# A change to a kernel

A Trainium2 kernel in raw Bass. Each change is traced through the code before it is run; then its result is given, and at the end why.

## The inputs

From the reference program:

~~~python
kernel_name = 'mk_gnn_resnorm_d2_gnn_r8_d9c200'
~~~

The reference program's inputs, by name, type and shape:

~~~text
x: float32 [1250, 768]
src: int32 [40000]
dst: int32 [40000]
L0_gnn_norm_g: float32 [768]
L0_gnn_norm_b: float32 [768]
L0_gnn_W1: float32 [768, 768]
L0_gnn_a_src1: float32 [4, 192]
L0_gnn_a_dst1: float32 [4, 192]
L0_gnn_b1: float32 [768]
L0_gnn_W2: float32 [768, 192]
L0_gnn_a_src2: float32 [2, 96]
L0_gnn_a_dst2: float32 [2, 96]
L0_gnn_b2: float32 [192]
L0_gnn_Wu: float32 [960, 768]
L0_gnn_bu: float32 [768]
L1_gnn_W1: float32 [768, 768]
L1_gnn_b1: float32 [768]
L1_gnn_W2: float32 [768, 768]
L1_gnn_b2: float32 [768]
~~~

## The kernel

This version passes the check below. Parts that the changes do not touch are left out, as marked.

~~~python
import numpy as np
from contextlib import ExitStack
import concourse.bass as bass
from concourse import mybir
F32, BF16 = mybir.dt.float32, mybir.dt.bfloat16
F16, F32R = mybir.dt.float16, mybir.dt.float32r
I32, U32, U16, I16 = mybir.dt.int32, mybir.dt.uint32, mybir.dt.uint16, mybir.dt.int16
ALU, ACT, AX = mybir.AluOpType, mybir.ActivationFunctionType, mybir.AxisListType
P = 128
N, E, D = 1250, 40000, 768
T = -(-N // P)
NP = T * P
NR = N - (T - 1) * P
KD = D // P
H1, C1 = 4, 192
H2, C2 = 2, 96
O2 = H2 * C2
HC = 96
NJ = D // HC
GW = C1 + 2
W = 32
NW = NP // W
WPT = P // W
WC = T * W
CH = -(-E // P)
UC = 2
USHIFT = UC.bit_length() - 1
PR = UC // 2
assert T * NP < 2 ** 15
UN = -(-CH // UC)
EC = 320
assert UN * UC <= EC
EG = -(-CH // P)
RING = 4
UW = 4
assert WPT * UW % RING == 0
HALF = D // 2
YA = 8
GA = 4
NYB = 3
EXACT = 4096
EPS = 1e-5
SLOPE = 0.2
NA = 6
EARLY = 2
LATE = 4
AHEAD = 5
PIECES = [(0, 512), (512, 1024), (1024, NP)]
VLO = 64
VR = VLO + H1 * T
SRC1 = 3 * H1
SRC2 = SRC1 + 6
BIG = 1e6
HUGE = 3e38
FAR = 1e30
X2 = 5
LAG = 2
A_BANKS = [(2, 3, 4), (6, 7, 4), (0, 1, 5), (2, 3, 4), (6, 7, 0), (1, 5, 2)]
B_BANKS = [(0, 1, 2), (3, 4, 5), (6, 7, 0), (1, 2, 3), (4, 5, 6), (7, 0, 1)]
H_RING = (3, 4, 6, 7)
F_RING = (2, 3, 4, 5)
assert T % 2 == 0 and PIECES[2][0] == YA * P
def build(nc, t_in, out):
    ctx = ExitStack()
    with ctx:
        base = -(-nc.sbuf_base // 64) * 64
        def at(name, shape, dt, offset):
            return nc.alloc_sbuf_tensor_at(name, shape, dt, offset=base + offset)
        R_X = 0
        R_CT = R_X + T * D * 4
        R_MASK = R_CT + T * NP * 2
        R_SPARE = R_MASK + T * NP * 2
        R_G = R_MASK + T * D * 4
        R_BIG = R_G + T * H1 * (C1 + 1) * 4
        R_WP = R_BIG + T * NP * 4
        R_T1 = R_WP + KD * H1 * GW * 4
        R_SM = R_T1 + 15616
        END = nc.sbuf_usable_end - base
# ... lines 79 to 114 left out
        y32 = at("y32", [P, T, D], F32, R_G)
        xTd = at("xTd", [P, 2, KD, P], F32, R_T1)
        wux = at("wux", [P, KD, D], F32, R_BIG)
        w1T = at("w1T", [HC, NJ, D], F32, R_BIG + KD * D * 4)
        ctmp = at("ctmp", [P, 2, T, P], F32, R_BIG + 18432)
        xT = at("xT", [P, 2, KD, P], F32, R_BIG + 28672)
# ... lines 121 to 130 left out
        ct32 = at("ct32", [P, T, NP], F32, R_BIG)
        wp = at("wp", [P, KD, H1, GW], F32, R_WP)
        wux2 = at("wux2", [P, KD, D], F32, R_WP)
        wuo = at("wuo", [P, H2, D], F32, R_WP)
        b2b = at("b2b", [P, O2], F32, R_T1 + 7776)
        a2b = at("a2b", [P, 2, O2], F32, R_T1 + 8544)
        ssB_a = at("ssB_a", [P, H1 - 1, NP], F32, R_WP)
        ssB_d = at("ssB_d", [P, NP], F32, R_G)
        scrap1 = at("scrap1", [P, NP], BF16, R_WP + 15360)
        scrap1b = at("scrap1b", [P, NP], BF16, R_T1 + 7680)
        scrap2b = at("scrap2b", [P, NP], BF16, R_G + 14400)
        uRow = at("uRow", [VR, P], F32R, R_T1 + 12800)
        uLine = at("uLine", [2 * T, P], F32, R_T1 + 12800)
        o2T = at("o2T", [P, 2, H2, P], F32, R_WP + 9472)
        gw1hi_b = at("gw1hi_b", [P, KD - GA, D], F32R, R_WP + 11520)
        gw2 = at("gw2", [P, KD, D], F32, R_WP)
        gw2lo = at("gw2lo", [P, KD, D], F32R, R_WP)
        ohs_abc = at("ohs_abc", [P, 3, PR, P, 2], BF16, R_T1)
        xohs = at("xohs", [P, 2, PR, P, 2], BF16, R_T1 + 3072)
        ohd_ab = at("ohd_ab", [P, 2, PR, WC, 2], BF16, R_T1 + 5120)
        xohd = at("xohd", [P, 2, PR, WC, 2], BF16, R_T1 + 10240)
        ohd_d = at("ohd_d", [P, PR, WC, 2], BF16, R_MASK + (T - 1) * NP * 2)
        vkey1 = at("vkey1", [P, WC, 2], I16, R_T1 + 7680)
        vkey2 = at("vkey2", [P, WC, 2], I16, R_T1 + 8960)
        vkey3 = at("vkey3", [P, WC, 2], I16, R_T1 + 1536)
        sRow = at("sRow", [VR, P], F32R, R_T1 + 12288)
        h2x = at("h2x", [P, T, H2, C2 + 1], F32, R_T1)
        gb1b = at("gb1b", [P, D], F32, R_T1 + 6144)
        hpre = at("hpre", [P, 2, HALF], F32, R_T1 + 9216)
        ybuf = at("ybuf", [P, NYB, D], F32, R_T1 + 6144)
        cur = [R_SM]
        def small(name, shape, dt):
            size = int(np.prod(shape[1:])) * (2 if dt in (BF16, F16, I16, U16) else 4)
            o = cur[0]
            cur[0] += -(-size // 32) * 32
            assert cur[0] <= END, (name, cur[0], END)
            return at(name, shape, dt, o)
# ... lines 168 to 209 left out
        ps = ctx.enter_context(nc.psum_tensor("ps", [P, 8, 512], F32))
        def sem(name):
            return ctx.enter_context(nc.semaphore(name))
# ... lines 213 to 219 left out
        l2_in, wux2_in, wuo_in = sem("l2_in"), sem("wux2_in"), sem("wuo_in")
# ... lines 221 to 244 left out
        svec_hi = sem("svec_hi")
        tp_ps, tp_out = sem("tp_ps"), sem("tp_out")
        cp_ps, cp_deg = sem("cp_ps"), sem("cp_deg")
        dn_ps = sem("dn_ps")
        dn_out, x_added = sem("dn_out"), sem("x_added")
        att_pre, att_exp, att_ready, att_used = sem("att_pre"), sem("att_exp"), sem("att_ready"), sem("att_used")
        vec_ready, row_ps, row_out = sem("vec_ready"), sem("row_ps"), sem("row_out")
        bc_ps, bc_out, mx_done = sem("bc_ps"), sem("bc_out"), sem("mx_done")
        acc_ps, acc_out = sem("acc_ps"), sem("acc_out")
        terms_ready, sums_out = sem("terms_ready"), sem("sums_out")
        stage2_done = sem("stage2_done")
        o2t_ps, o2t_out, o_ps, o_out = sem("o2t_ps"), sem("o2t_out"), sem("o_ps"), sem("o_out")
        xv_ready, xsd_ready, x1_ready = sem("xv_ready"), sem("xsd_ready"), sem("x1_ready")
        zhi_out, zlo_out = sem("zhi_out"), sem("zlo_out")
        a_ps, ahi_out, alo_out = sem("a_ps"), sem("ahi_out"), sem("alo_out")
        b_ps, bhi_out, blo_out = sem("b_ps"), sem("bhi_out"), sem("blo_out")
        ones_row = sem("ones_row")
        deg_ready, sq_ready, dinv_ready = sem("deg_ready"), sem("sq_ready"), sem("dinv_ready")
        dmax_ready, dmax_ps, wide_ready = sem("dmax_ready"), sem("dmax_ps"), sem("wide_ready")
        ct32_ready = sem("ct32_ready")
        h_ps, h_pre, h_relu, h_out, hlo_out = sem("h_ps"), sem("h_pre"), sem("h_relu"), sem("h_out"), sem("hlo_out")
        gw1_hi, gw1_lo, gw2_hi, gw2_lo = sem("gw1_hi"), sem("gw1_lo"), sem("gw2_hi"), sem("gw2_lo")
        f_ps, f_out, fv_ready, fsd_ready, f_ready = sem("f_ps"), sem("f_out"), sem("fv_ready"), sem("fsd_ready"), sem("f_ready")
        stored = [sem(f"stored{k}") for k in range(NYB)]
        u_dram = nc.dram_tensor("u_dram", (H1, 2 * NP), F32).ap()
        u_written, u_in = sem("u_written"), sem("u_in")
        def chain(eng, own):
            count = [0]
            def step(ins):
                count[0] += 1
                ins.then_inc(own, 1)
                eng.wait_ge(own, count[0])
            return step
        def window_range(eng, w, *which):
            lim = {0: (0, NW * UN - 1), 1: (1, NW * UN), 2: (0, UN - UW - 1)}
            return [nc.values_load(rngrow[0:1, bass.ds(4 * w + k, 1)], engines=(eng.engine,), min_val=lim[k][0],
                                   max_val=lim[k][1], skip_runtime_bounds_check_because="clamped when the ranges are made")
                    for k in which]
        def ring_src(slot):
            return ohs_abc[:, slot, :, :, :] if slot < 3 else ohs_d[:, :, :, :]
        def ring_dst(slot):
            return ohd_ab[:, slot, :, :, :] if slot < 2 else ohd_c[:, :, :, :] if slot == 2 else ohd_d[:, :, :, :]
        def ylo(q, c0, c1):
            return ylo_a[:, q, c0:c1] if q < YA else ylo_b[:, q - YA, c0:c1]
        def gw1hi(c, c0, c1):
            return gw1hi_a[:, c, c0:c1] if c < GA else gw1hi_b[:, c - GA, c0:c1]
        def u_pieces(hp):
            return SRC1 if hp == 0 else SRC2 + 6 + 6 * (hp - H1)
        def src_row(hp):
            return ([ssB_a[:, h, :] for h in range(H1 - 1)] + [ssB_b[:, :], ssB_c[:, :], ssB_d[:, :]])[hp]
        def acc_bank(hp, b):
            return (0, 1, 2, 3, 4, 6, 7)[(5 * hp + b) % 7] if hp < H1 else b
        def att_place(n):
            return (n + NA - EARLY) % NA
        def a_place(f, k):
            c0, c1 = PIECES[k]
            first = 256 if (f, k) == (1, 2) else 0
            return ps[:, A_BANKS[f][k], first:first + c1 - c0]
        def b_place(f, k):
            c0, c1 = PIECES[k]
            return ps[:, B_BANKS[f][k], 0:c1 - c0]
        def freed(banks, n, bank):
            before = [m for m in range(n) if banks[m // 3][m % 3] == bank]
            return before[-1] + 1 if before else 0
        def lo_rows(k, f):
            c0, c1 = PIECES[k]
            a0, a1 = c0 // P, c1 // P
            return (ylo_a[:, a0:a1] if a0 < YA else ylo_b[:, a0 - YA:a1 - YA])[:, :, f * P:(f + 1) * P]
        def xt_bank(q, k):
            return (0, 7)[k] if q in (X2, X2 + 1) else 2 + k
        def xu_bank(q, k):
            return (0, 7)[k] if q == X2 else k
        def wide_counts(eng):
            eng.wait_ge(wide_ready, 1)
            return nc.values_load(wide[0:1, 0:1], engines=(eng.engine,), min_val=0, max_val=1,
                                  skip_runtime_bounds_check_because="the result of a comparison")
        block = ctx.enter_context(nc.Block())
        @block.sync
        def _(sp):
            for k in range(2):
                sp.dma_start(w1[:, :, k * HALF:(k + 1) * HALF], t_in["L0_gnn_W1"][:, k * HALF:(k + 1) * HALF].rearrange("(k p) n -> p k n", p=P)).then_inc(w1_in[k], 16)
            for k, nm in enumerate(("L0_gnn_norm_g", "L0_gnn_norm_b")):
                sp.dma_start(grows[k * KD:(k + 1) * KD, :], t_in[nm].rearrange("(k p) -> k p", p=P)).then_inc(vecs_in, 16)
            for k, nm in enumerate(("L0_gnn_a_src1", "L0_gnn_a_dst1")):
                sp.dma_start(arows[k * NJ:(k + 1) * NJ, :], t_in[nm].rearrange("h (j p) -> (h j) p", p=HC)).then_inc(vecs_in, 16)
            sp.dma_start(arows[2 * NJ:3 * NJ, :], t_in["L0_gnn_b1"].rearrange("(j p) -> j p", p=HC)).then_inc(vecs_in, 16)
            sp.wait_ge(pad_set, 1)
            full = E // P - (EG - 1) * P
            for k, a in enumerate((t_in["src"], t_in["dst"])):
                sp.dma_start(edges[:, 0:EG - 1, k, :], a[0:(EG - 1) * P * P].rearrange("(g r e) -> r g e", g=EG - 1, e=P)).then_inc(edges_in, 16)
                sp.dma_start(edges[0:full, EG - 1, k, :], a[(EG - 1) * P * P:(EG - 1) * P * P + full * P].rearrange("(r e) -> r e", e=P)).then_inc(edges_in, 16)
                sp.dma_start(edges[full:full + 1, EG - 1, k, 0:E % P], a[E - E % P:E].rearrange("(r e) -> r e", r=1)).then_inc(edges_in, 16)
            sp.dma_start(w2x[:, :, 0:C1], t_in["L0_gnn_W2"].rearrange("(j p) n -> p j n", p=HC)).then_inc(w2_in, 16)
            xin = t_in["x"]
            sp.dma_start(xs[:, 0:T - 1, :], xin[0:(T - 1) * P, :].rearrange("(t p) n -> p t n", p=P)).then_inc(x_in, 16)
            sp.wait_ge(pad_set, 2)
            sp.dma_start(xs[0:NR, T - 1, :], xin[(T - 1) * P:N, :]).then_inc(x_in, 16)
            sp.dma_start(wux[:, :, :], t_in["L0_gnn_Wu"][0:D, :].rearrange("(k p) n -> p k n", p=P)).then_inc(wux_in, 16)
            sp.wait_ge(rng_ready, 1)
            sp.dma_start(rngrow[0:1, :], rngi[:, :]).then_inc(rng_row_in, 16)
            for hp in range(1, H1):
                sp.wait_ge(row_out, 2 + hp)
                sp.dma_start(u_dram[hp, :].rearrange("(r p) -> r p", p=P), uLine[:, :]).then_inc(u_written, 16)
                sp.wait_ge(u_written, 16 * hp)
                if hp > 1:
                    sp.wait_ge(att_pre, T * (hp - 1))
                sp.dma_start(uB[:, hp % 2, :, :].rearrange("p a n -> p (a n)"), u_dram[hp:hp + 1, :].to_broadcast([P, 2 * NP])).then_inc(u_in, 16)
                if hp == 1:
                    sp.wait_ge(mx_done, H1 * T)
                    sp.dma_start(b2b[:, :], t_in["L0_gnn_b2"].rearrange("(a n) -> a n", a=1).to_broadcast([P, O2])).then_inc(l2_in, 16)
                    for k, nm in enumerate(("L0_gnn_a_src2", "L0_gnn_a_dst2")):
                        sp.dma_start(a2b[:, k, :], t_in[nm].rearrange("(a h) c -> a (h c)", a=1).to_broadcast([P, O2])).then_inc(l2_in, 16)
                    sp.dma_start(wux2[:, :, :], t_in["L0_gnn_Wu"][0:D, :].rearrange("(k p) n -> p k n", p=P)).then_inc(wux2_in, 16)
            sp.wait_ge(row_out, 2 + H1 + H2)
            sp.dma_start(u_dram[0, :].rearrange("(r p) -> r p", p=P), uLine[:, :]).then_inc(u_written, 16)
            sp.wait_ge(u_written, 16 * H1)
            sp.wait_ge(att_pre, T * H1)
            sp.dma_start(uB[:, (H1 + 1) % 2, :, :].rearrange("p a n -> p (a n)"), u_dram[0:1, :].to_broadcast([P, 2 * NP])).then_inc(u_in, 16)
            sp.wait_ge(mx_done, (H1 + H2) * T)
            sp.dma_start(gw1[:, :, :], t_in["L1_gnn_W1"].rearrange("(k p) n -> p k n", p=P)).then_inc(gw1_in, 16)
            sp.wait_ge(dn_ps, 4 * T)
            sp.dma_start(wuo[0:HC, :, :], t_in["L0_gnn_Wu"][D:D + O2, :].rearrange("(o p) n -> p o n", p=HC)).then_inc(wuo_in, 16)
            sp.dma_start(wuo[HC:HC + 1, 1, :], t_in["L0_gnn_bu"].rearrange("(a n) -> a n", a=1)).then_inc(wuo_in, 16)
            sp.wait_ge(acc_out, 5 * (H1 + H2))
            sp.dma_start(gb1b[:, :], t_in["L1_gnn_b1"].rearrange("(a n) -> a n", a=1).to_broadcast([P, D])).then_inc(gcn_in, 16)
            sp.dma_start(gb2b[:, :], t_in["L1_gnn_b2"].rearrange("(a n) -> a n", a=1).to_broadcast([P, D])).then_inc(gcn_in, 16)
            sp.wait_ge(h_ps, 2 * T)
            sp.dma_start(gw2[:, :, :], t_in["L1_gnn_W2"].rearrange("(k p) n -> p k n", p=P)).then_inc(gw2_in, 16)
            for q in range(T):
                sp.wait_ge(f_ready, q + 1)
                rows = P if q < T - 1 else NR
                sp.dma_start(out[q * P:q * P + rows, :], ybuf[0:rows, q % NYB, :]).then_inc(stored[q % NYB], 16)
            for k in range(NYB):
                sp.wait_ge(stored[k], 16 * len(range(k, T, NYB)))
        @block.gpsimd
        def _(pool):
            step = chain(pool, pool_own)
            pool.memset(edges[:, EG - 1, :, :], -1).then_inc(pad_set, 1)
            pool.wait_ge(pad_set, 1)
            pool.memset(xs[96:P, T - 1, :], 0.0).then_inc(pad_set, 1)
            pool.wait_ge(pad_set, 2)
            io = dict(allow_small_or_imprecise_dtypes=True)
            for m in (identf, identb):
                step(pool.memset(m[:, :], 0.0))
                step(pool.affine_select(out=m[:, :], in_=m[:, :], compare_op=ALU.not_equal, fill=1.0, base=0, pattern=[[-1, P]], channel_multiplier=1))
                if m is identf:
                    pool.sem_inc(ident_ready, 1)
            step(pool.memset(tri[:, :], 1.0))
            step(pool.affine_select(out=tri[:, :], in_=tri[:, :], compare_op=ALU.is_gt, fill=0.0, base=0, pattern=[[1, NW]], channel_multiplier=-1))
            step(pool.iota(chunkno[:, :], pattern=[[1, EG * P]], base=0, channel_multiplier=0, **io))
            step(pool.iota(wlim[:, :], pattern=[[W - 1, 2]], base=0, channel_multiplier=W, **io))
            step(pool.memset(ones[:, :], 1.0))
            step(pool.memset(epsc[:, :], EPS))
            step(pool.memset(farc[:, :], FAR))
            step(pool.iota(vkey[:, :, :], pattern=[[NP, T], [1, W], [0, 2]], base=0, channel_multiplier=0, **io))
            step(pool.iota(iota[:, :, :], pattern=[[1, P], [0, 2]], base=0, channel_multiplier=0, **io))
            pool.iota(wcol[:, :], pattern=[[W, NW]], base=0, channel_multiplier=0, **io).then_inc(const_a, 1)
            pool.wait_ge(const_a, 1)
            for w, table in enumerate((vkey1, vkey2, vkey3)):
                pool.iota(table[:, :, :], pattern=[[NP, T], [1, W], [0, 2]], base=W * (w + 1), channel_multiplier=0, **io).then_inc(vkeys_set, 1)
            for wu, loaded in ((wux, wux_in), (wux2, wux2_in)):
                pool.wait_ge(loaded, 16)
                for k in range(KD):
                    block_k = wu[:, k, k * P:(k + 1) * P]
                    pool.tensor_tensor(block_k, block_k, identf[:, :], ALU.add).then_inc(wu_plus, 1)
            pool.wait_ge(dn_ps, 4 * T)
            pool.memset(o2T[HC:HC + 1, :, 1, :], 1.0).then_inc(ones_row, 1)
        @block.vector
        def _(v):
            step = chain(v, v_own)
            S, Dn = edges[:, :, 0, :], edges[:, :, 1, :]
            v.wait_ge(const_a, 1)
            v.wait_ge(edges_in, 96)
            v.tensor_scalar(shi[:, :, :], S, 7, None, ALU.arith_shift_right)
            v.tensor_scalar(slo[:, :, :], S, P - 1, None, ALU.bitwise_and)
            v.tensor_reduce(dminmax[:, 0, :], Dn, AX.X, ALU.max)
            step(v.tensor_reduce(dminmax[:, 1, :], Dn.bitcast(U32), AX.X, ALU.min))
            v.scalar_tensor_tensor(shir[:, :, :], shi[:, :, :], float(NP), Dn, ALU.mult, ALU.add)
            v.tensor_copy(slor[:, :, :], slo[:, :, :])
# ... lines 424 to 447 left out
            def moments(q0, q1):
                for q in range(q0, q1):
                    for k in range(2):
                        last = v.bn_stats(stats[:, q, k, :], xs[:, q, k * HALF:(k + 1) * HALF])
                last.then_inc(stats_own, 1)
                v.wait_ge(stats_own, (q0 + 1) // 2 + 1)
                for q in range(q0, q1):
                    last = v.bn_aggr(mv[:, q, :], stats[:, q, :, :])
                last.then_inc(var_ready, 1)
            def scales(q0, q1):
                n = (q0 + 1) // 2 + 1
                v.wait_ge(sd_ready, n)
                v.reciprocal(rstd[:, q0:q1], sd[:, q0:q1]).then_inc(rstd_own, 1)
                v.wait_ge(rstd_own, n)
                v.scalar_tensor_tensor(nmr[:, q0:q1], mv[:, q0:q1, 0:1].rearrange("p t a -> p (t a)"), -1.0, rstd[:, q0:q1], ALU.mult, ALU.mult).then_inc(rstd_ready, 1)
            def pair(q):
                return 2 * q + 1, min(2 * q + 3, T)
# ... lines 465 to 468 left out
            def maximum(h, q, done):
                if done > 1:
                    v.wait_ge(mx_done, done - 1)
                place = ((scrap1, scrap1b) if h < H1 else (scrap, scrap2b))[done % 2]
                v.tensor_tensor_reduce(out=place[:, 0:N], in0=src_row(h)[:, 0:N], in1=mask[:, q, 0:N], scale=1.0, scalar=-FAR,
                                       op0=ALU.subtract, op1=ALU.max, accum_out=mx[:, h % H1, q:q + 1]).then_inc(mx_done, 1)
            def one_hots(p0, src_hot, dst_hot, vk, kv, done):
                v.tensor_tensor(src_hot, iota[:, None, :, :].to_broadcast([P, PR, P, 2]), sloT[:, bass.ds(p0, PR), None, :].to_broadcast([P, PR, P, 2]), ALU.is_equal)
                v.tensor_tensor(dst_hot, vk[:, None, :, :].to_broadcast([P, PR, WC, 2]), kv[:, bass.ds(p0, PR), None, :].to_broadcast([P, PR, WC, 2]), ALU.is_equal).then_inc(done, 1)
# ... lines 478 to 498 left out
            def tile_key(q):
                v.tensor_scalar(key[:, q % 2, :, :].rearrange("p a c -> p (a c)"), keyT[:, :, :].rearrange("p a c -> p (a c)"), wcol[:, WPT * q:WPT * q + 1], None,
                                ALU.subtract).then_inc(v_own, 1)
            def tile(q, r, behind, last, limits):
                v.wait_ge(v_own, V0 + q + 1)
# ... lines 504 to 514 left out
                if last:
# ... lines 516 to 518 left out
                    v.wait_ge(svec_hi, 1)
                    v.tensor_tensor(svec[:, VLO:VLO + H1 * T], a4, svec[:, 0:H1 * T].bitcast(F32), ALU.subtract).then_inc(vec_ready, 1)
                return window(q, r, 3, limits)
            v.memset(svec[:, :].bitcast(F32), 0.0)
# ... lines 523 to 530 left out
            def vstep(ins):
                n_own[0] += 1
                ins.then_inc(v_own, 1)
                v.wait_ge(v_own, n_own[0])
            def give_u(hp):
# ... lines 536 to 550 left out
                vstep(v.tensor_copy(uvecs[:, 0:2 * T], u))
                v.tensor_tensor(uvecs[:, VLO:VLO + 2 * T], u, uvecs[:, 0:2 * T].bitcast(F32), ALU.subtract).then_inc(vec_ready, 1)
            v.memset(g[:, :, :, C1:C1 + 1], 1.0).then_inc(stage2_done, 1)
            v.tensor_scalar(s08[:, :, :], ssrc[:, :, :], SLOPE - 1.0, None, ALU.mult)
            def maxima(h, q0=0, q1=T):
                v.wait_ge(bc_out, 3 * (h + 1))
                for q in range(q0, q1):
                    v.wait_ge(cp_deg, 3 * (q + 1) + 4)
                    maximum(h, q, T * h + q)
# ... lines 560 to 575 left out
            def mult(hp, q):
                n = hp * T + q
                v.wait_ge(att_exp, n + 1)
                a = att[:, att_place(n), 0:N]
                v.scalar_tensor_tensor(a, a, HUGE, ct[:, q, 0:N], ALU.min, ALU.mult).then_inc(att_ready, 1)
# ... lines 581 to 635 left out
            def score_terms(k):
                weights = a2b[:, k, :].rearrange("p (o n) -> p o n", o=H2)[:, None, :, :].to_broadcast([P, T, H2, C2])
                return v.tensor_tensor(terms[:, :, :, :], h2x[:, :, :, 0:C2], weights, ALU.mult)
# ... lines 639 to 641 left out
            vstep(v.tensor_copy(svec[:, 0:H2 * T], a2))
            v.tensor_tensor(svec[:, VLO:VLO + H2 * T], a2, svec[:, 0:H2 * T].bitcast(F32), ALU.subtract).then_inc(vec_ready, 1)
            v.tensor_scalar(s08[:, 0:H2, :], ssrc[:, 0:H2, :], SLOPE - 1.0, None, ALU.mult)
            score_terms(1).then_inc(terms_ready, 1)
# ... lines 646 to 655 left out
            def first_weight_low(c0, c1):
                for c in range(c0, c1):
                    v.wait_ge(gw1_hi, c + 1)
                    v.tensor_tensor(gw1lo[:, c, :], gw1[:, c, :], gw1hi(c, 0, D).bitcast(F32), ALU.subtract).then_inc(gw1_lo, 1)
            def half_stats(q, x, k):
                return v.bn_stats(stats[:, q, k, :], x[:, k * HALF:(k + 1) * HALF])
            def norm_tail(q, x, var_sem, sd_sem, dst, done):
                v.bn_aggr(mv[:, q, :], stats[:, q, :, :]).then_inc(var_sem, 1)
                v.wait_ge(sd_sem, q + 1)
                vstep(v.reciprocal(rstd[:, q:q + 1], sd[:, q:q + 1]))
                v.tensor_scalar(dst, x, mv[:, q, 0:1], rstd[:, q:q + 1], ALU.subtract, ALU.mult).then_inc(done, 1)
            v.wait_ge(att_used, (H1 + H2) * T)
            def messages(y):
                steps = n_own[0]
                def residual(q):
                    for k in range(2):
                        v.wait_ge(o_ps, 2 * q + k + 1)
                        xo = xs[:, q, k * HALF:(k + 1) * HALF]
                        v.tensor_tensor(xo, ps[:, k, 0:HALF], xo, ALU.add).then_inc(o_out, 1)
                def variance(q):
                    for k in range(2):
                        v.wait_ge(o_out, 2 * q + k + 1)
                        last = half_stats(q, xs[:, q, :], k)
                    vstep(last)
                    v.bn_aggr(mv[:, q, :], stats[:, q, :, :]).then_inc(xv_ready, 1)
                def normalised(q):
                    v.wait_ge(xsd_ready, q + 1)
                    vstep(v.reciprocal(rstd[:, q:q + 1], sd[:, q:q + 1]))
                    v.tensor_scalar(xs[:, q, :], xs[:, q, :], mv[:, q, 0:1], rstd[:, q:q + 1], ALU.subtract, ALU.mult).then_inc(x1_ready, 1)
                def message_low(q):
                    need = (3 * D * 4 // 3 * (q + 1) - 1) // (2 * NP) + 1 if q < YA else T
                    v.wait_ge(ct32_ready, need)
                    v.wait_ge(zhi_out, q + 1)
                    v.scalar_tensor_tensor(ylo(q, 0, D), xs[:, q, :], dinv[:, q:q + 1], y(q, 0, D), ALU.mult, ALU.subtract).then_inc(zlo_out, 1)
                def sums_low(f, place, hi_out, done):
                    for k in range(3):
                        v.wait_ge(hi_out, 3 * f + k + 1)
                        c0, c1 = PIECES[k]
                        v.tensor_tensor(lo_rows(k, f), place(f, k).rearrange("p (t n) -> p t n", n=P),
                                        yhi[:, c0 // P:c1 // P, f * P:(f + 1) * P].bitcast(F32), ALU.subtract).then_inc(done, 1)
                v.wait_ge(x_added, 2 * T)
                for q in range(T):
                    residual(q)
                    if q > 0:
                        normalised(q - 1)
                    variance(q)
                    if q > 0:
                        message_low(q - 1)
                normalised(T - 1)
                message_low(T - 1)
                for f in range(KD):
                    sums_low(f, a_place, ahi_out, alo_out)
                    if f == 2:
                        first_weight_low(0, KD)
# ... lines 710 to 714 left out
                def hidden_low(n):
                    q, k = n // 2, n % 2
                    v.wait_ge(h_out, n + 1)
                    v.scalar_tensor_tensor(ylo(q, k * HALF, (k + 1) * HALF), hpre[:, n % 2, :], dinv[:, q:q + 1],
                                           y(q, k * HALF, (k + 1) * HALF), ALU.mult, ALU.subtract).then_inc(hlo_out, 1)
                for n in range(2 * T):
                    q, k = n // 2, n % 2
# ... lines 722 to 729 left out
                for f in range(KD):
                    sums_low(f, b_place, bhi_out, blo_out)
                    if f == 1:
                        for c in range(KD):
                            v.wait_ge(gw2_hi, c + 1)
                            v.tensor_tensor(gw2lo[:, c, :], gw2[:, c, :], gw2hi[:, c, :].bitcast(F32), ALU.subtract).then_inc(gw2_lo, 1)
                taken, n_own[0] = n_own[0] - steps, steps
                return taken
            def wide_y(q, c0, c1):
                return y32[:, q, c0:c1]
            def narrow_y(q, c0, c1):
                return yhi[:, q, c0:c1].bitcast(F32)
# ... lines 742 to 746 left out
            for q in range(T):
                if q >= NYB:
                    v.wait_ge(stored[q % NYB], 16 * (q // NYB))
                for k in range(2):
                    v.wait_ge(f_ps, 2 * q + k + 1)
                    v.scalar_tensor_tensor(ybuf[:, q % NYB, k * HALF:(k + 1) * HALF], ps[:, F_RING[(2 * q + k) % 4], 0:HALF], dinv[:, q:q + 1],
                                           xs[:, q, k * HALF:(k + 1) * HALF], ALU.mult, ALU.add).then_inc(f_out, 1)
                    v.wait_ge(f_out, 2 * q + k + 1)
                    last = half_stats(q, ybuf[:, q % NYB, :], k)
# ... lines 756 to 758 left out
        def _(a):
            def copy(dst, src, done, **kw):
                a.activation(dst, src, ACT.Copy, **kw).then_inc(done, 1)
            for j in range(NJ):
# ... lines 763 to 774 left out
            def deviations(q0, q1):
                a.wait_ge(var_ready, (q0 + 1) // 2 + 1)
                a.activation(sd[:, q0:q1], mv[:, q0:q1, 1:2], ACT.Sqrt, bias=epsc[:, 0:1]).then_inc(sd_ready, 1)
            def transposed(q, dst):
                for k in range(2):
                    a.wait_ge(tp_ps, 2 * q + k + 1)
                    for c in range(3):
                        kk = 3 * k + c
                        step = a.activation(dst[:, kk, :], ps[:, 4 + k, c * P:(c + 1) * P], ACT.Identity,
                                            bias=gcol[:, KD + kk:KD + kk + 1], scale=gcol[:, kk:kk + 1])
                    step.then_inc(tp_out, 1)
# ... lines 786 to 799 left out
            def counts_out(q):
                for k, (c0, c1) in enumerate(PIECES):
                    a.wait_ge(cp_ps, 3 * q + k + 1)
                    a.activation(mask[:, bass.ds(q, 1), c0:c1], ps[:, 4 + k, 0:c1 - c0].rearrange("p (a n) -> p a n", a=1), ACT.Relu, bias=farc[:, 0:1], scale=-FAR)
                    a.activation(ps[:, 4 + k, 0:c1 - c0], ps[:, 4 + k, 0:c1 - c0], ACT.Copy,
                                 accum_out=degp[:, bass.ds(q, 1), k:k + 1]).then_inc(cp_deg, 1)
            def x_out(i, w):
                a.wait_ge(dn_ps, 2 * T + 2 * i + w + 1)
                copy(xs[:, i, w * HALF:(w + 1) * HALF], ps[:, 2 + w, 0:HALF], x_added)
            def row_copy(k, rows):
                a.wait_ge(row_ps, k + 1)
                copy(rows[:, :], ps[0:VR, 5, 0:P], row_out)
            def source_piece(n):
                a.wait_ge(bc_ps, n + 1)
                c0, c1 = PIECES[n % 3]
                copy(src_row(n // 3)[:, c0:c1], ps[:, 4 + n % 4, 0:c1 - c0], bc_out)
            def fixed_place(q, r):
                a.activation(xh[:, r, :], xs[:, bass.ds(q, 1), :], ACT.Identity, bias=nmr[:, bass.ds(q, 1)], scale=rstd[:, bass.ds(q, 1)]).then_inc(xh_ready, 1)
            def counts_done(q, r):
                a.wait_ge(win_out, WPT * q + WPT + 2)
                copy(ct[:, :, bass.ds(q * P, P)], ctmp[:, r, :, :], ct_out)
            def dense_out(q, k):
                a.wait_ge(dn_ps, 2 * q + k + 1)
                h0 = 2 * k
                psv = ps[:, 2 + k, 0:2 * GW].rearrange("p (h n) -> p h n", h=2)
                a.activation(g[:, q, h0:h0 + 2, 0:C1], psv[:, :, 0:C1], ACT.Copy)
                a.activation(ssrc[:, h0:h0 + 2, q:q + 1], psv[:, :, C1:C1 + 1], ACT.Copy)
                copy(sdst[:, h0:h0 + 2, q:q + 1], psv[:, :, C1 + 1:C1 + 2], dn_out)
# ... lines 828 to 854 left out
            def pieces_out(n, dsts, m0, m1):
                for m in range(m0, m1):
                    a.wait_ge(bc_ps, n + m + 1)
                    copy(dsts[m], ps[:, 6 + m % 2, 0:dsts[m].shape[1]], bc_out)
            def broadcast(k, n, rows, dsts):
                row_copy(k, rows)
                pieces_out(n, dsts, 0, len(dsts))
            def u_rows(hp):
                return [uB[:, hp % 2, j, c0:c1] for j in range(2) for c0, c1 in PIECES]
            def broadcast_u(hp):
                if hp > 0:
                    a.wait_ge(u_written, 16 * (H1 - 1))
                    a.wait_ge(att_pre, T * (hp - 1))
                broadcast(1 + hp + (hp >= H1), u_pieces(hp), uRow, u_rows(hp))
            def head(hp, nxt):
                h = hp if hp < H1 else hp - H1
                for q in range(T):
# ... lines 872 to 875 left out
                    if nxt is not None and q == AHEAD:
                        a.wait_ge(row_ps, 2 + nxt)
                        if nxt > 1:
                            a.wait_ge(u_written, 16 * (nxt - 1))
                        copy(uLine[:, :], ps[0:2 * T, 5, 0:P], row_out)
                    if n < EARLY:
                        x_half2(X2 - 1, n)
                    if hp == H1 and q == 0:
                        x_half2(T - 2, 1)
                        a.wait_ge(row_ps, 2 + H1 + H2)
                        copy(uLine[:, :], ps[0:2 * T, 5, 0:P], row_out)
                    if hp == H1 and q in (4, 7):
                        k = (4, 7).index(q)
                        a.wait_ge(dn_ps, 2 * T + 2 * (T - 1) + k + 1)
                        copy(xs[:, T - 1, k * HALF:(k + 1) * HALF], ps[:, 6 + k, 0:HALF], x_added)
                    if hp == H1 + 1 and 1 < q < 2 + KD:
                        if q == 2:
                            a.wait_ge(gw1_in, 16)
                        copy(gw1hi(q - 2, 0, D), gw1[:, q - 2, :], gw1_hi)
            def x_transposed(q):
                if q == X2:
                    a.wait_ge(att_used, T * (H1 - 1) + T // 2)
                for k in range(2):
                    a.wait_ge(tp_ps, 2 * T + 2 * q + k + 1)
                    copy((xTd if q < X2 else xT2)[:, q % 2, 3 * k:3 * k + 3, :], ps[:, xt_bank(q, k), 0:HALF].rearrange("p (k n) -> p k n", k=3), tp_out)
            def x_half2(q, k):
                a.wait_ge(dn_ps, 2 * T + 2 * q + k + 1)
                copy(xs[:, q, k * HALF:(k + 1) * HALF], ps[:, xu_bank(q, k), 0:HALF], x_added)
            def x_out2(q):
                x_half2(q, 0)
                x_half2(q, 1)
            def score_sums():
                a.wait_ge(terms_ready, 1)
                for q in range(T):
                    for o in range(H2):
                        last = a.activation(terms[:, q, o, :], terms[:, q, o, :], ACT.Copy, accum_out=sdst[:, o, q:q + 1])
                last.then_inc(sums_out, 1)
# ... lines 913 to 941 left out
                    score_sums()
                elif q == T - 2:
                    broadcast_u(H1)
            for hp in range(H1, H1 + H2):
                head(hp, None)
            a.wait_ge(dinv_ready, 1)
            a.wait_ge(ones_row, 1)
            def messages(counts, ydst):
                def o2_transposes(q):
                    a.wait_ge(o2t_ps, q + 1)
                    if q >= 2:
                        a.wait_ge(o_ps, 2 * (q - 2) + 2)
                    copy(o2T[0:HC, q % 2, :, :], ps[0:HC, 5, 0:2 * P].rearrange("p (o n) -> p o n", o=2), o2t_out)
                def deviation(q):
                    a.wait_ge(xv_ready, q + 1)
                    a.activation(sd[:, q:q + 1], mv[:, q, 1:2], ACT.Sqrt, bias=epsc[:, 0:1]).then_inc(xsd_ready, 1)
                def count_tile(q):
                    copy(counts[:, q, :], ct[:, q, :], ct32_ready)
                def message_high(q):
                    a.wait_ge(x1_ready, q + 1)
                    copy(ydst[:, q, :], xs[:, q, :], zhi_out, scale=dinv[:, q:q + 1])
                a.wait_ge(att_used, T * (H1 + H2))
                o2_transposes(0)
                o2_transposes(1)
                count_tile(0)
                count_tile(1)
                deviation(0)
                o2_transposes(2)
                done = 2
                for q in range(T):
                    message_high(q)
                    if q + 1 < T:
                        deviation(q + 1)
                    if q + 3 < T:
                        o2_transposes(q + 3)
                    for _ in range(2 if q == 4 else 1):
                        if done < T:
                            count_tile(done)
                            done += 1
                def sums_high(f, place, sums_ps, done, last):
                    a.wait_ge(sums_ps, last)
                    for k, (c0, c1) in enumerate(PIECES):
                        if place is a_place and (f, k) == (1, 2):
                            a.wait_ge(alo_out, 3)
                        copy(yhi[:, c0 // P:c1 // P, f * P:(f + 1) * P], place(f, k).rearrange("p (t n) -> p t n", n=P), done)
                a.wait_ge(zlo_out, T)
                for f in range(KD):
                    sums_high(f, a_place, a_ps, ahi_out, max(3 * f + 3, 6))
                for n in range(2 * T):
                    q, k = n // 2, n % 2
                    a.wait_ge(h_pre, n + 1)
                    a.activation(hpre[:, n % 2, :], hpre[:, n % 2, :], ACT.Relu).then_inc(h_relu, 1)
                    a.wait_ge(h_relu, n + 1)
                    a.wait_ge(h_ps, 2 * q + 2)
                    copy(ydst[:, q, k * HALF:(k + 1) * HALF], hpre[:, n % 2, :], h_out, scale=dinv[:, q:q + 1])
                a.wait_ge(hlo_out, 2 * T)
                for f in range(KD):
                    sums_high(f, b_place, b_ps, bhi_out, 3 * f + 3)
                    if f == 1:
                        a.wait_ge(gw2_in, 16)
                        for c in range(KD):
                            copy(gw2hi[:, c, :], gw2[:, c, :], gw2_hi)
# ... lines 1004 to 1011 left out
        def _(t):
            def mm(o, lhsT, rhs, start, stop, **kw):
                return t.matmul(o, lhsT, rhs, start=start, stop=stop, **kw)
            t.sem_inc(unit_used, RING)
# ... lines 1016 to 1034 left out
            t.transpose(ps[:, 0, 0:2 * KD], grows[:, :], identf[0:2 * KD, 0:2 * KD])
            t.transpose(ps[0:HC, 1, 0:3 * NJ], arows[:, :], identf[0:3 * NJ, 0:3 * NJ]).then_inc(vec_t, 1)
            t.wait_ge(const_a, 1)
            t.wait_ge(diag_ready, 1)
# ... lines 1039 to 1046 left out
            def normal_transposes(q, place):
                t.wait_ge(xh_ready, q + 1)
                for k in range(2):
                    for c in range(3):
                        kk = 3 * k + c
                        step = t.transpose(ps[:, 4 + k, c * P:(c + 1) * P], place[:, kk * P:(kk + 1) * P], identf[:, :])
                    step.then_inc(tp_ps, 1)
            t.wait_ge(bcols_set, 1)
            for k in range(KD):
                if k == 2:
                    t.wait_ge(keys_out, 1)
                    t.wait_ge(cnt_ready, 1)
                    mm(ps[0:NW, 4, 0:1], tri[:, :], rng[:, 3:4], True, True).then_inc(base_ps, 1)
                for hh in range(2):
                    n = 2 * k + hh
# ... lines 1062 to 1077 left out
            def edge_window(q, w, limits):
# ... lines 1079 to 1091 left out
                with t.Fori(first, end) as n:
# ... lines 1093 to 1096 left out
                    last.then_inc(extra_used, 1)
                mm(ps[:, w % 2, bass.ds(q * W, W)], identb[:, :], identb[:, w * W:(w + 1) * W], False, True, skip_group_check=True).then_inc(win_ps, 1)
                return nxt
            def count_transposes(q, r):
                t.wait_ge(win_out, WPT * q + WPT + 2)
                for k, (c0, c1) in enumerate(PIECES):
                    for c in range(c0 // P, c1 // P):
                        last = t.transpose(ps[:, 4 + k, c * P - c0:(c + 1) * P - c0], ctmp[:, r, c, :], identf[:, :])
                    last.then_inc(cp_ps, 1)
            def source_rows(n0, n1):
                for n in range(n0, n1):
                    if n >= 4:
                        t.wait_ge(bc_out, n - 3)
                    hp, (c0, c1) = n // 3, PIECES[n % 3]
                    for c in range(c0 // P, c1 // P):
                        row = hp * T + c
                        last = mm(ps[:, 4 + n % 4, c * P - c0:(c + 1) * P - c0], sel[:, row:row + 1].to_broadcast([VR, P]), sRow1[:, :], True, True)
                    last.then_inc(bc_ps, 1)
# ... lines 1115 to 1143 left out
            def x_transposes(q):
                if q == X2:
                    t.wait_ge(acc_out, 5 * (H1 - 1))
                for k in range(2):
                    if q > 0:
                        t.wait_ge(tp_out, 2 * T + 2 * (q - 1) + k + 1)
                    for c in range(3):
                        kk = 3 * k + c
                        last = t.transpose(ps[:, xt_bank(q, k), c * P:(c + 1) * P], xs[:, q, kk * P:(kk + 1) * P], identf[:, :])
                    last.then_inc(tp_ps, 1)
            def x_wu_half(q, k, bank):
                x_t, wu = (xTd, wux) if q < X2 else (xT2, wux2)
                t.wait_ge(tp_out, 2 * T + 2 * (X2 + 1 if q == X2 else q) + 2)
                if q > 0:
                    t.wait_ge(x_added, 2 * (q - 1) + k + 1)
                for c in range(KD):
                    last = mm(ps[:, bank, 0:HALF], x_t[:, q % 2, c, :], wu[:, c, k * HALF:(k + 1) * HALF], c == 0, c == KD - 1)
                last.then_inc(dn_ps, 1)
            def x_wu(q):
                for k in range(2):
                    x_wu_half(q, k, xu_bank(q, k))
            def to_row(k, vec):
                t.wait_ge(vec_ready, k + 1)
                t.wait_ge(row_out, k)
                t.transpose(ps[0:VR, 5, 0:P], vec[:, :].bitcast(F32), identf[:, :]).then_inc(row_ps, 1)
            def broadcast(k, n, vec, rows, parts):
                to_row(k, vec)
                row_pieces(k, n, rows, 0, 3 * parts)
            def row_pieces(k, n, rows, m0, m1):
                t.wait_ge(row_out, k + 1)
                for m in range(m0, m1):
                    j, (c0, c1) = m // 3, PIECES[m % 3]
                    t.wait_ge(bc_out, n if m < 2 else n + m - 1)
                    for c in range(c0 // P, c1 // P):
                        row = j * T + c
                        last = mm(ps[:, 6 + m % 2, c * P - c0:(c + 1) * P - c0], sel[:, row:row + 1].to_broadcast([VR, P]), rows[:, :], True, True)
                    last.then_inc(bc_ps, 1)
            def broadcast_u(hp):
                broadcast(1 + hp + (hp >= H1), u_pieces(hp), uvecs, uRow, 2)
# ... lines 1183 to 1255 left out
                if hp == H1 + 1:
                    is_wide = wide_counts(t)
                head(hp, None)
            def split_product(bank, stat, mov, c, done):
                mm(bank, stat[0], mov[0], c == 0, False)
                mm(bank, stat[0], mov[1], False, False)
                last = mm(bank, stat[1], mov[0], False, c == KD - 1)
                if c == KD - 1:
                    last.then_inc(done, 1)
            def o2_transposes(q):
                t.wait_ge(acc_out, 5 * (H1 + H2 - 1) + q // 2 + 1)
                if q > 0:
                    t.wait_ge(o2t_out, q)
                for o in range(H2):
                    last = t.transpose(ps[0:HC, 5, o * P:(o + 1) * P], out2[:, q, o * C2:(o + 1) * C2], identf[:, :])
                last.then_inc(o2t_ps, 1)
            def o_half(q, k):
                t.wait_ge(o2t_out, q + 1)
                if q > 0:
                    t.wait_ge(o_out, 2 * (q - 1) + k + 1)
                else:
                    t.wait_ge(acc_out, 5 * (H1 + H2 - 1) + k + 1)
                mm(ps[:, k, 0:HALF], o2T[0:HC, q % 2, 0, :], wuo[0:HC, 0, k * HALF:(k + 1) * HALF], True, False)
                mm(ps[:, k, 0:HALF], o2T[0:HC + 1, q % 2, 1, :], wuo[0:HC + 1, 1, k * HALF:(k + 1) * HALF], False, True).then_inc(o_ps, 1)
            def first_layer(counts, parts):
                def sums(f, q):
                    for n, part in enumerate(parts):
                        t.wait_ge((zhi_out, zlo_out)[n], q + 1)
                        final = q == T - 1 and n == len(parts) - 1
                        for k, (c0, c1) in enumerate(PIECES):
                            if q == 0 and n == 0:
                                t.wait_ge(alo_out, freed(A_BANKS, 3 * f + k, A_BANKS[f][k]) if f >= 2 else 0)
                            last = mm(a_place(f, k), part(q, f * P, (f + 1) * P), counts[:, q, c0:c1], q == 0 and n == 0 and (f, k) != (1, 2), final,
                                      skip_group_check=True)
                            if final:
                                last.then_inc(a_ps, 1)
                def pair(q):
                    t.wait_ge(ct32_ready, q + 1)
                    sums(0, q)
                    sums(1, q)
                t.wait_ge(row_out, 2 + H1 + H2)
                t.wait_ge(wuo_in, 32)
                o2_transposes(0)
                o_half(0, 0)
                o2_transposes(1)
                o_half(0, 1)
                for q in range(1, T):
                    o_half(q, 0)
                    if q + 1 < T:
                        o2_transposes(q + 1)
                    o_half(q, 1)
                    if q == LAG:
                        t.wait_ge(acc_out, 5 * (H1 + H2))
                    if q >= LAG:
                        pair(q - LAG)
                t.wait_ge(o_out, 2 * T)
                for q in range(T - LAG):
                    sums(2, q)
                for q in range(T - LAG, T):
                    pair(q)
                    sums(2, q)
                for f in range(3, KD):
                    for q in range(T):
                        sums(f, q)
                t.wait_ge(gw1_lo, KD)
                for n in range(2 * T):
                    q, k = n // 2, n % 2
                    if n < 4:
                        t.wait_ge(alo_out, freed(A_BANKS, 3 * KD, H_RING[n]))
                    else:
                        t.wait_ge(h_pre, n - 3)
                    for c in range(KD):
                        if n == 0 or c == KD - 1:
                            t.wait_ge(alo_out, 3 * c + 1 + next(m for m, (_, c1) in enumerate(PIECES) if q * P < c1))
                        split_product(ps[:, H_RING[n % 4], 0:HALF], (yhi[:, q, c * P:(c + 1) * P], ylo(q, c * P, (c + 1) * P)),
                                      (gw1hi(c, k * HALF, (k + 1) * HALF), gw1lo[:, c, k * HALF:(k + 1) * HALF]), c, h_ps)
# ... lines 1332 to 1356 left out
            def gcn(counts, parts):
                first_layer(counts, parts)
                second_layer(counts, parts)
# ... lines 1360 to 1364 left out
_INS = ["x", "src", "dst", "L0_gnn_norm_g", "L0_gnn_norm_b", "L0_gnn_W1", "L0_gnn_a_src1", "L0_gnn_a_dst1", "L0_gnn_b1",
        "L0_gnn_W2", "L0_gnn_a_src2", "L0_gnn_a_dst2", "L0_gnn_b2", "L0_gnn_Wu", "L0_gnn_bu", "L1_gnn_W1", "L1_gnn_b1",
        "L1_gnn_W2", "L1_gnn_b2"]
def kernel(**inputs):
# ... lines 1369 to 1374 left out
    for name in _INS:
        a = _np.ascontiguousarray(inputs[name])
        arrays[f"in_{name}"] = a
        tensors[name] = nc.dram_tensor(f"in_{name}", a.shape, _mybir.dt.from_np(a.dtype), kind="ExternalInput").ap()
    out = nc.dram_tensor("out", (N, D), _mybir.dt.float32, kind="ExternalOutput").ap()
# ... lines 1380 to 1382 left out
~~~

## The check

Each version is built for the chip and then run in the instruction-level simulator with its race detector on. The run must end, and the outputs must be finite and agree with the reference within bounds. A version can fail by a data race, a semaphore race, a deadlock, NaN or inf, wrong values, a read of memory that it has not written, or a refusal by the build. The simulator fills memory that was never written with NaN and refuses most reads of bytes that still belong to an earlier tile. The race detector takes semaphore waits and drains, with what follows from them, as order. Queue order serves between TensorE's matmuls and transposes, except in the row-tile case below; on another engine it does not order a compute instruction's write after an earlier compute instruction's read, whatever the distance. It also counts as data races, when nothing orders them, two engines on one PSUM bank and 32-partition quadrant, reads included; two matmuls from different row tiles of one tiling mode into one bank and quadrant; and two Pool instructions in which different Q7 cores both read or both write the same 16 partitions, the cores being counted from each operand's start partition. A wait on an engine's compute instruction covers its earlier compute instructions. Most reads of SBUF or PSUM bytes last written under another tensor's name are refused, padding included.

## Change 1, to the kernel above

~~~diff
--- before.py
+++ after.py
@@ -141,8 +141,11 @@
         scrap2b = at("scrap2b", [P, NP], BF16, R_G + 14400)
         uRow = at("uRow", [VR, P], F32R, R_T1 + 12800)
         uLine = at("uLine", [2 * T, P], F32, R_T1 + 12800)
-        o2T = at("o2T", [P, 2, H2, P], F32, R_WP + 9472)
-        gw1hi_b = at("gw1hi_b", [P, KD - GA, D], F32R, R_WP + 11520)
+        wuohi = at("wuohi", [P, H2, D], F32R, R_WP + H2 * D * 4)
+        wuolo = at("wuolo", [P, H2, D], F32R, R_WP)
+        o2Thi = at("o2Thi", [P, 2, H2, P], F32R, R_T1 + 9216)
+        o2Tlo = at("o2Tlo", [P, 2, H2, P], F32R, R_T1 + 11264)
+        gw1hi_b = at("gw1hi_b", [P, KD - GA, D], F32R, R_WP + 2 * H2 * D * 4)
         gw2 = at("gw2", [P, KD, D], F32, R_WP)
         gw2lo = at("gw2lo", [P, KD, D], F32R, R_WP)
         ohs_abc = at("ohs_abc", [P, 3, PR, P, 2], BF16, R_T1)
@@ -254,6 +257,7 @@
         terms_ready, sums_out = sem("terms_ready"), sem("sums_out")
         stage2_done = sem("stage2_done")
         o2t_ps, o2t_out, o_ps, o_out = sem("o2t_ps"), sem("o2t_out"), sem("o_ps"), sem("o_out")
+        o2tlo_out, wuo_hi, wuo_lo = sem("o2tlo_out"), sem("wuo_hi"), sem("wuo_lo")
         xv_ready, xsd_ready, x1_ready = sem("xv_ready"), sem("xsd_ready"), sem("x1_ready")
         zhi_out, zlo_out = sem("zhi_out"), sem("zlo_out")
         a_ps, ahi_out, alo_out = sem("a_ps"), sem("ahi_out"), sem("alo_out")
@@ -408,7 +412,12 @@
                     block_k = wu[:, k, k * P:(k + 1) * P]
                     pool.tensor_tensor(block_k, block_k, identf[:, :], ALU.add).then_inc(wu_plus, 1)
             pool.wait_ge(dn_ps, 4 * T)
-            pool.memset(o2T[HC:HC + 1, :, 1, :], 1.0).then_inc(ones_row, 1)
+            pool.memset(o2Thi[HC:HC + 1, :, 1, :].bitcast(F32), 1.0).then_inc(ones_row, 1)
+            pool.wait_ge(ones_row, 1)
+            pool.wait_ge(wuo_hi, 2)
+            pool.tensor_tensor(wuolo[0:HC, 0, :], wuo[0:HC, 0, :], wuohi[0:HC, 0, :].bitcast(F32), ALU.subtract).then_inc(wuo_lo, 1)
+            pool.wait_ge(wuo_lo, 1)
+            pool.tensor_tensor(wuolo[0:HC + 1, 1, :], wuo[0:HC + 1, 1, :], wuohi[0:HC + 1, 1, :].bitcast(F32), ALU.subtract).then_inc(wuo_lo, 1)
         @block.vector
         def _(v):
             step = chain(v, v_own)
@@ -667,8 +676,14 @@
             v.wait_ge(att_used, (H1 + H2) * T)
             def messages(y):
                 steps = n_own[0]
+                def o2t_low(q):
+                    v.wait_ge(o2t_out, q + 1)
+                    v.tensor_tensor(o2Tlo[0:HC, q % 2, :, :], ps[0:HC, 5, 0:2 * P].rearrange("p (o n) -> p o n", o=2),
+                                    o2Thi[0:HC, q % 2, :, :].bitcast(F32), ALU.subtract).then_inc(o2tlo_out, 1)
                 def residual(q):
                     for k in range(2):
+                        if k == 1 and q + 1 < T:
+                            o2t_low(q + 1)
                         v.wait_ge(o_ps, 2 * q + k + 1)
                         xo = xs[:, q, k * HALF:(k + 1) * HALF]
                         v.tensor_tensor(xo, ps[:, k, 0:HALF], xo, ALU.add).then_inc(o_out, 1)
@@ -694,6 +709,7 @@
                         v.tensor_tensor(lo_rows(k, f), place(f, k).rearrange("p (t n) -> p t n", n=P),
                                         yhi[:, c0 // P:c1 // P, f * P:(f + 1) * P].bitcast(F32), ALU.subtract).then_inc(done, 1)
                 v.wait_ge(x_added, 2 * T)
+                o2t_low(0)
                 for q in range(T):
                     residual(q)
                     if q > 0:
@@ -888,6 +904,10 @@
                         k = (4, 7).index(q)
                         a.wait_ge(dn_ps, 2 * T + 2 * (T - 1) + k + 1)
                         copy(xs[:, T - 1, k * HALF:(k + 1) * HALF], ps[:, 6 + k, 0:HALF], x_added)
+                    if hp == H1 + 1 and q < 2:
+                        if q == 0:
+                            a.wait_ge(wuo_in, 32)
+                        copy(wuohi[0:HC + q, q, :], wuo[0:HC + q, q, :], wuo_hi)
                     if hp == H1 + 1 and 1 < q < 2 + KD:
                         if q == 2:
                             a.wait_ge(gw1_in, 16)
@@ -951,7 +971,7 @@
                     a.wait_ge(o2t_ps, q + 1)
                     if q >= 2:
                         a.wait_ge(o_ps, 2 * (q - 2) + 2)
-                    copy(o2T[0:HC, q % 2, :, :], ps[0:HC, 5, 0:2 * P].rearrange("p (o n) -> p o n", o=2), o2t_out)
+                    copy(o2Thi[0:HC, q % 2, :, :], ps[0:HC, 5, 0:2 * P].rearrange("p (o n) -> p o n", o=2), o2t_out)
                 def deviation(q):
                     a.wait_ge(xv_ready, q + 1)
                     a.activation(sd[:, q:q + 1], mv[:, q, 1:2], ACT.Sqrt, bias=epsc[:, 0:1]).then_inc(xsd_ready, 1)
@@ -1265,18 +1285,23 @@
             def o2_transposes(q):
                 t.wait_ge(acc_out, 5 * (H1 + H2 - 1) + q // 2 + 1)
                 if q > 0:
-                    t.wait_ge(o2t_out, q)
+                    t.wait_ge(o2tlo_out, q)
                 for o in range(H2):
                     last = t.transpose(ps[0:HC, 5, o * P:(o + 1) * P], out2[:, q, o * C2:(o + 1) * C2], identf[:, :])
                 last.then_inc(o2t_ps, 1)
             def o_half(q, k):
-                t.wait_ge(o2t_out, q + 1)
+                t.wait_ge(o2tlo_out, q + 1)
                 if q > 0:
                     t.wait_ge(o_out, 2 * (q - 1) + k + 1)
                 else:
                     t.wait_ge(acc_out, 5 * (H1 + H2 - 1) + k + 1)
-                mm(ps[:, k, 0:HALF], o2T[0:HC, q % 2, 0, :], wuo[0:HC, 0, k * HALF:(k + 1) * HALF], True, False)
-                mm(ps[:, k, 0:HALF], o2T[0:HC + 1, q % 2, 1, :], wuo[0:HC + 1, 1, k * HALF:(k + 1) * HALF], False, True).then_inc(o_ps, 1)
+                for o in range(H2):
+                    rows = HC + o
+                    cols = slice(k * HALF, (k + 1) * HALF)
+                    mm(ps[:, k, 0:HALF], o2Thi[0:rows, q % 2, o, :], wuohi[0:rows, o, cols], o == 0, False)
+                    mm(ps[:, k, 0:HALF], o2Thi[0:rows, q % 2, o, :], wuolo[0:rows, o, cols], False, False)
+                    last = mm(ps[:, k, 0:HALF], o2Tlo[0:HC, q % 2, o, :], wuohi[0:HC, o, cols], False, o == 1)
+                last.then_inc(o_ps, 1)
             def first_layer(counts, parts):
                 def sums(f, q):
                     for n, part in enumerate(parts):
@@ -1294,7 +1319,7 @@
                     sums(0, q)
                     sums(1, q)
                 t.wait_ge(row_out, 2 + H1 + H2)
-                t.wait_ge(wuo_in, 32)
+                t.wait_ge(wuo_lo, 2)
                 o2_transposes(0)
                 o_half(0, 0)
                 o2_transposes(1)
~~~

### Trace

1. The diff, hunk by hunk.
- Allocation: `o2T` goes. `wuohi` is at R_WP+6144, `wuolo` at R_WP (over `wuo`), `o2Thi` at R_T1+9216 and `o2Tlo` at R_T1+11264. `gw1hi_b` moves from R_WP+11520 to R_WP+12288.
- Semaphores: `o2tlo_out`, `wuo_hi` and `wuo_lo` are added.
- Pool: the ones row goes to `o2Thi`, then two subtracts fill `wuolo`.
- Vector: `o2t_low(q)` reads PSUM bank 5 and writes `o2Tlo`. It is called before the loop and inside `residual`.
- Scalar: `wuohi` copies in head H1+1 at q 0 and 1; the transposed copy goes to `o2Thi`.
- TensorE: waits move to `o2tlo_out`, `o_half` has six matmuls, and the start wait is `wuo_lo` 2.

2. Extents. `wuo`/`wuolo` take R_WP+0..6144, `wuohi` 6144..12288, `gw1hi_b` 12288..18432. The region is 6*4*194*4 = 18624 bytes, so it fits. `o2Thi` is R_T1+9216..11264 and `o2Tlo` 11264..13312, inside 15616.

3. Can the new R_WP writes meet live `wux2` (18432 bytes)? Its last reader is `x_wu`, ending at `dn_ps` 4T. The wuo DMAs follow `sp.wait_ge(dn_ps, 4 * T)`. Scalar waits for `2 * T + 2 * (T - 1) + k + 1` = 40 at head H1, q=7, before head H1+1. `ssB_a` and `scrap1` are finished by `mx_done` 40, which precedes the wux2 load. `gw2` loads only after `h_ps` 2T, when TensorE has finished with `gw1hi_b`. No conflict among printed buffers.

4. Does `o2Thi` hit `a2b` (R_T1+8544..10080)? It does: the ones row on partition 96 covers 9728..10240 and 10752..11264. `score_terms(1)` reads `a2b[:, 1]` at 9312..10080. The Pool memset needs `dn_ps` 40. The last x_wu half waits for `x_added` 2*(T-2)+2 = 18, given by Scalar's `x_half2(T - 2, 1)` in head H1. That comes after `score_sums`, whose `a.wait_ge(terms_ready, 1)` covers the read. That chain orders the write after the read.

5. `h2x` ends at 7760, `b2b` at 8544 and `gb1b` at 9216, so none touches the new pair. `vkey2`, `xohd` and `scrap1b` belong to the counting or first-layer phases. `hpre` (9216..12288) and `ybuf` are written by Vector after its waits on all `o_ps`, so after the last read of the o2T halves.

6. `o2Tlo` slot 1, o=1 sits on 12800..13312, which is `uRow` and `uLine`; slot 1, o=0 is `sRow` at 12288. Could `o2t_low(1)` overwrite a live row? Vector passed `att_used` (H1+H2)*T. The last attention needs the last `u_in`, issued after `u_written` 64, which is the DMA read of `uLine`. The reads of `uRow` and `sRow` by matmuls end in `bc_ps`, then `bc_out`, which the layer-2 work depends on. These accesses are past.

7. Hidden buffers (left-out allocation lines: `scrap`, `xT2`, `out2`, `terms`) might lie in R_T1+10080..12288 or R_WP+6144..9472. The printed lines do not decide this.

8. Scalar stall: `a.wait_ge(wuo_in, 32)` now comes at head 5, q=0. SP reaches that DMA after `row_out` 8, `att_pre` 40, `mx_done` 60 and `dn_ps` 40. Formerly Scalar waited on `gw1_in`, also behind `mx_done` 60, at q=2. The question is whether Vector's last maxima need Scalar's exponents of head 5, q 0 or 1. The Vector `head` body is left out, so this two-trip advance remains a small risk. `maxima` itself waits for `bc_out` 3 * (h + 1) and `cp_deg`.

9. Pool chain. The memset starts at partition 96 and the subtracts at 0, so different Q7 cores serve partition 96; `pool.wait_ge(ones_row, 1)` orders them. Between the subtracts stands `wuo_lo` 1. Each subtract is in place over bytes last written as `wuo`; plane 1 is untouched by the first. Scalar's reads of `wuo` are closed by `wuo_hi` 2. Row 96 of plane 1 comes from the bias DMA, and `wuohi[0:HC + q, q, :]` with q=1 gives 97 rows. All operands are SBUF, legal for Pool.

10. Bank 5. Scalar reads after `o2t_ps`; Vector reads after `o2t_out` q+1; the next transpose waits for `o2tlo_out` q. Scalar's read q+1 lies behind that transpose. Two engines never overlap. `sums(2, 0)` takes bank 5 after `o_out` 20, and Vector issued `o2t_low(9)` before that final add, so its completion is covered by the wait. Vector's subtract has only one PSUM input.

11. Slots. `o2t_low(2)` rewrites slot 0. It waits for `o2t_out` 3, and Scalar's copy 2 waited for `o_ps` 2, both halves of q=0. For q=9: copy 9 waits for `o_ps` 16, which frees slot 1.

12. Deadlock, first trips. Vector runs low(0), giving `o2tlo_out` 1. TensorE does half(0,0), transposes(1), half(0,1). Vector adds `o_ps` 1, then low(1) needs `o2t_out` 2, which Scalar issues before `deviation(0)`. Then `o_ps` 2, variance(0). Scalar passes deviation(0) and copy 2, needing `o2t_ps` 3; TensorE gives it after half(1,0), which needs `o2tlo_out` 2 and `o_out` 1. low(2) in residual(1) then proceeds.

13. Middle, q=5. low(6) in residual(5) needs copy 6, in Scalar's trip 3 after message_high(3) and deviation(4). Those need normalised(3) and variance(4), both in Vector's trip 4. Transposes(6) need `o2tlo_out` 6, from residual(4), and half(5,0) needs `o_out` 9. TensorE's previous `pair(2)` needs `zlo_out` 3 from Vector trip 3. No cycle.

14. Last, q=9: no low call, because `q + 1 < T` fails. low(9) ran in residual(8), fed by Scalar trip 6. Ten `o2tlo_out` increments match `o_half(9)`'s wait for 10. At q==LAG, `acc_out` 30 does not follow from the new Vector work unless the hidden collection is late; transposes(8) already need 30.

15. Arithmetic. Per o: hi*hi, hi*lo, lo*hi; only the first matmul has start True and the last has stop at o==1. The ones row meets bias hi and bias lo through rows = 97; `o2Tlo` uses 96 rows, so unwritten row 96 is never read. Only lo*lo is lost, which is tiny. Both operands are float32r. K of 96 or 97 spans the same full row tile. The ones row is written through `.bitcast(F32)`; 1.0 is exact in any rounding. Whether a builder check objects to that producer, the Trainium skill does not say.

16. Weighing. No printed line yields a fault. The riskiest new access is the ones row over `a2b`, closed by `a.wait_ge(terms_ready, 1)` ahead of the last `x_added` and `dn_ps` 40. What remains is an unseen buffer under the moved tiles or the earlier `wuo_in` wait. The forecast is that the version passes.

Verdict before the run: it passes the check (chance of passing: 77 in 100).

### Result

The version passed the check. It also gave the right result on a Trainium2 chip.

## Why change 1 passed

A near version failed with a data race:

~~~text
RaceCondition: Serialization hazard (Pool instruction with Q7 core 0 writing SBUF partitions 96-111 then Pool instruction with Q7 core 6 writing SBUF partitions 96-111): the earlier instruction is Pool instruction #37 and engine Pool is only synchronized with Pool instructions through #36 when the current instruction issues; two Q7 cores both reading, or both writing, the same 16 SBUF partitions at the same time can corrupt data and hang the Pool engine (seen on trn2 hardware). Make the Pool engine wait for the earlier instruction's completion before it issues the current one.
Earlier instruction:
[cut]
~~~

From that version to this one:

~~~diff
--- before.py
+++ after.py
@@ -414,6 +414,8 @@
             pool.wait_ge(dn_ps, 4 * T)
             pool.memset(o2Thi[HC:HC + 1, :, 1, :].bitcast(F32), 1.0).then_inc(ones_row, 1)
+            pool.wait_ge(ones_row, 1)
             pool.wait_ge(wuo_hi, 2)
             pool.tensor_tensor(wuolo[0:HC, 0, :], wuo[0:HC, 0, :], wuohi[0:HC, 0, :].bitcast(F32), ALU.subtract).then_inc(wuo_lo, 1)
+            pool.wait_ge(wuo_lo, 1)
             pool.tensor_tensor(wuolo[0:HC + 1, 1, :], wuo[0:HC + 1, 1, :], wuohi[0:HC + 1, 1, :].bitcast(F32), ALU.subtract).then_inc(wuo_lo, 1)
         @block.vector
~~~

The easiest place to break is Pool. The memset of `o2Thi[HC:HC + 1, :, 1, :]` starts at partition 96, so Q7 core 0 writes 96-111. The second subtract, on `wuolo[0:HC + 1, 1, :]`, starts at 0 and has 97 rows, so core 6 writes that group. The bytes differ, but the check's rule and the message make two cores writing the same 16 partitions a hazard. Pool program order does not close it. `pool.wait_ge(ones_row, 1)` does.

The near version lacks that wait and `pool.wait_ge(wuo_lo, 1)`. Its message names core 0, then core 6, both writing 96-111. The earlier one, #37, is likely the memset, and the later one the second subtract. The first subtract stops at partition 95, so it has no core 6 share. Since a wait on an engine's compute instruction covers its earlier compute instructions, the `wuo_lo` wait alone would also cover the memset for the second subtract (not run). The two subtracts both start at 0 and use the same core per partition.

Elsewhere, bank 5 passes from Scalar to Vector by `v.wait_ge(o2t_out, q + 1)` and to TensorE by `t.wait_ge(o2tlo_out, q)`.

The trace in hindsight. The forecast was right. Step 9 decided it: it names the different start partitions and the `ones_row` wait, the fault the near run shows. Recounted and holding: `gw1hi_b` ends at 18432, the ones row occupies 9728..10240 and 10752..11264, copy 9 needs `o_ps` 16, and `half(5,0)` needs `o_out` 9.

Step 14's "transposes(8) already need 30" has the right number, but they are issued at q=7, after the q=2 wait, so they do not support that wait; the point rests on the left-out collection. Steps 7 and 8 rest on left-out allocations and the Vector head. Step 15's "same full row tile" is a guess. The pass settles these doubts, and the `.bitcast(F32)` one, for the check.

To carry over. When a change adds Pool instructions whose operands start at different partitions, count the Q7 cores from each start, and look for a completion wait wherever two cores write the same 16 partitions, even if the bytes differ.
